# A change to a kernel

A Trainium2 kernel in Tile for eight cores. Each change is traced through the code before it is run; then its result is given, and at the end why.

## The inputs

From the reference program:

~~~python
kernel_name = 'mk_cond_seq_d2_seqx_r4_0ddc69'
~~~

The reference program's inputs, by name, type and shape, before any split over the cores:

~~~text
x: bfloat16 [4, 512, 256]
cond_1024: bfloat16 [4, 256]
L0_cond_ln1_w: bfloat16 [256]
L0_cond_ln1_b: bfloat16 [256]
L0_cond_ln2_w: bfloat16 [256]
L0_cond_ln2_b: bfloat16 [256]
L0_cond_wq: bfloat16 [256, 256]
L0_cond_bq: bfloat16 [256]
L0_cond_wk: bfloat16 [256, 256]
L0_cond_bk: bfloat16 [256]
L0_cond_wv: bfloat16 [256, 256]
L0_cond_bv: bfloat16 [256]
L0_cond_wo: bfloat16 [256, 256]
L0_cond_bo: bfloat16 [256]
L0_cond_wt_attn: bfloat16 [256, 512]
L0_cond_bt_attn: bfloat16 [512]
L0_cond_wt_ffn: bfloat16 [256, 512]
L0_cond_bt_ffn: bfloat16 [512]
L0_cond_w1: bfloat16 [256, 1024]
L0_cond_b1: bfloat16 [1024]
L0_cond_w2: bfloat16 [1024, 256]
L0_cond_b2: bfloat16 [256]
L1_cond_Wm: bfloat16 [256, 1536]
L1_cond_bm: bfloat16 [1536]
L1_cond_Lam_re: bfloat16 [64]
L1_cond_Lam_im: bfloat16 [64]
L1_cond_B_re: bfloat16 [64, 256]
L1_cond_B_im: bfloat16 [64, 256]
L1_cond_C_re: bfloat16 [256, 64]
L1_cond_C_im: bfloat16 [256, 64]
L1_cond_D_diag: bfloat16 [256]
L1_cond_log_step: bfloat16 [64]
L1_cond_Wc: bfloat16 [256, 512]
L1_cond_bc: bfloat16 [512]
L1_cond_W1: bfloat16 [256, 1024]
L1_cond_b1: bfloat16 [1024]
L1_cond_W2: bfloat16 [1024, 256]
L1_cond_b2: bfloat16 [256]
~~~

## The kernel

This version passes the check below.

~~~python
import contextlib
import ml_dtypes
import numpy as np
from concourse import bass, mybir
F32 = mybir.dt.float32
BF = mybir.dt.bfloat16
I32 = mybir.dt.int32
AF = mybir.ActivationFunctionType
ALU = mybir.AluOpType
AX = mybir.AxisListType
ENG = mybir.EngineType
EPS = 1e-5
MAGIC = 12582912.0
TWO_PI = float(2 * np.pi * (1 - 1e-6))
def input_shard_spec():
    return {
        "x": (("core_a", "core_b"), None, None),
        "cond_1024": (("core_a", "core_b"), None),
    }
def _consts():
    c = np.zeros((128, 450), np.float32)
    c[:, 0:128] = np.eye(128)
    for p in range(128):
        c[p, 128 + (p + 64) % 128] = 1.0
    c[0, 256:384] = 1.0
    for h in range(2):
        c[:, 384 + 32 * h:400 + 32 * h] = np.arange(1, 17)
        c[:, 400 + 32 * h:416 + 32 * h] = 16 * np.arange(16) + 256 * h
    c[0:64, 448] = 1.0
    c[64:, 448] = -1.0
    c[:, 449] = 1.0
    return c.astype(ml_dtypes.bfloat16)
def _selector():
    c = np.zeros((8, 2, 4, 128), np.float32)
    for r in range(8):
        c[r, r // 4, r % 4, :] = 1.0
    return c.reshape(8, 1024).astype(ml_dtypes.bfloat16)
def kernel(tc, ins, outs):
    nc = tc.nc
    out = outs[0]
    V, S, G, P = nc.vector, nc.scalar, nc.gpsimd, nc.tensor
    with contextlib.ExitStack() as es:
        sb = es.enter_context(tc.tile_pool(name="sb", bufs=1))
        wk2 = es.enter_context(tc.tile_pool(name="wk2", bufs=2))
        wk4 = es.enter_context(tc.tile_pool(name="wk4", bufs=4))
        PS = bass.MemoryType.PSUM
        pp = es.enter_context(tc.tile_pool(name="pp", bufs=1, space=PS))
        wkp9 = es.enter_context(tc.tile_pool(name="wkp9", bufs=12))
        es.enter_context(tc.manual_schedule())
        def T(name, shape, dtype=F32):
            return sb.tile(shape, dtype, name=name)
        def wview(key):
            return ins[key][:, :].rearrange("(t p) n -> p t n", p=128)
        def rview(key, lo=0, n=None):
            r = ins[key][:] if n is None else ins[key][lo:lo + n]
            return r.rearrange("(o n) -> o n", o=1)
        def chunks(key, lo=0, n=None):
            r = ins[key][:] if n is None else ins[key][lo:lo + n]
            return r.rearrange("(t p) -> t p", p=128)
        cst = T("cst", [128, 450], BF)
        ident = cst[:, 0:128]
        swp = cst[:, 128:256]
        e0 = cst[:, 256:384]
        sg = cst[:, 448:449]
        RC1 = T("RC1", [128, 128], BF)
        RC2 = T("RC2", [128, 128], BF)
        BP = T("BP", [128, 1280], BF)
        SEL = T("SEL", [128, 2, 512], BF)
        BC = T("BC", [128, 2, 128], BF)
        wqp = T("wqp", [128, 2, 16, 32], BF)
        wkp = T("wkp", [128, 2, 16, 32], BF)
        RC0 = T("RC0", [8, 128], BF)
        bS = [pp.tile([128, 512], F32, name=f"bS{i}") for i in range(3)]
        bT = [pp.tile([128, 512], F32, name=f"bT{i}") for i in range(4)]
        bA = pp.tile([128, 512], F32, name="bA")
        QM = T("QM", [128, 4, 256], BF)
        Ms = T("Ms", [128, 8, 128], BF)
        Vau = T("Vau", [128, 4, 16, 17], BF)
        ones1 = T("ones1", [1, 1], BF)
        mhalf = T("mhalf", [128, 2])
        mone = T("mone", [128, 1])
        ebase = T("ebase", [128, 1])
        hsel = T("hsel", [128, 2])
        V.memset(wqp[:], 0.0)
        V.memset(ones1[:], 1.0)
        V.memset(RC1[:], 0.0)
        V.memset(RC1[32:36, :].rearrange("p (j d) -> p j d", d=32)[:, :, 16:17], 1.0)
        V.memset(mhalf[:], -0.5)
        V.memset(RC2[:], 0.0)
        V.memset(wkp[:], 0.0)
        V.memset(ebase[:], float(np.e))
        V.memset(mone[:], -1.0)
        V.memset(hsel[:, 0:1], 0.0)
        V.memset(hsel[:, 1:2], 1.0)
        V.memset(BC[:], 0.0)
        V.memset(BP[:], 0.0)
        x_sb = T("x_sb", [128, 4, 256], BF)
        cond_r = T("cond_r", [1, 256], BF)
        R3 = T("R3", [3, 64], BF)
        wta = T("wta", [128, 2, 512], BF)
        wk_s = T("wk_s", [128, 2, 256], BF)
        wq_s = T("wq_s", [128, 2, 256], BF)
        wv_s = T("wv_s", [128, 2, 256], BF)
        wo_s = T("wo_s", [128, 2, 256], BF)
        wtf = T("wtf", [128, 2, 512], BF)
        Wm_s = T("Wm_s", [128, 2, 1536], BF)
        Wc_s = T("Wc_s", [128, 2, 512], BF)
        w1_s = T("w1_s", [128, 2, 1024], BF)
        w2_s = T("w2_s", [128, 8, 256], BF)
        W1_s = T("W1_s", [128, 2, 1024], BF)
        W2_s = T("W2_s", [128, 8, 256], BF)
        Bst = T("Bst", [128, 256], BF)
        Cst = T("Cst", [128, 2, 3, 64], BF)
        B2_r = T("B2_r", [1, 256], BF)
        cdram = nc.inline_tensor(_consts(), name="cst_tab")
        sdram = nc.inline_tensor(_selector(), name="sel_tab")
        D = nc.sync.dma_start
        Dg = G.dma_start
        def padded(t):
            return t.rearrange("p (j d) -> p j d", d=32)[:, :, 0:16]
        D(out=x_sb[:], in_=ins["x"][0].rearrange("(t p) d -> p t d", p=128))
        S.dma_start(out=cond_r[:], in_=ins["cond_1024"][:, :])
        D(out=cst[:], in_=cdram[:, :])
        D(out=wta[:], in_=wview("L0_cond_wt_attn"))
        Dg(out=RC0[0:4, :], in_=chunks("L0_cond_bt_attn"))
        Dg(out=RC0[4:6, :], in_=chunks("L0_cond_ln1_w"))
        Dg(out=RC0[6:8, :], in_=chunks("L0_cond_ln1_b"))
        for i, key in enumerate(("L1_cond_log_step", "L1_cond_Lam_im", "L1_cond_Lam_re")):
            D(out=R3[i:i + 1, :], in_=rview(key))
        D(out=wk_s[:], in_=wview("L0_cond_wk"))
        D(out=wq_s[:], in_=wview("L0_cond_wq"))
        D(out=padded(RC1[0:4, :]), in_=ins["L0_cond_bq"][:].rearrange("(g j d) -> g j d", g=4, j=4))
        D(out=padded(RC1[32:36, :]), in_=ins["L0_cond_bk"][:].rearrange("(g j d) -> g j d", g=4, j=4))
        D(out=BP[0:1, 0:256], in_=rview("L0_cond_bv"))
        D(out=wv_s[:], in_=wview("L0_cond_wv"))
        D(out=wtf[:], in_=wview("L0_cond_wt_ffn"))
        D(out=Wm_s[:], in_=wview("L1_cond_Wm"))
        D(out=Wc_s[:], in_=wview("L1_cond_Wc"))
        D(out=RC2[18:20, :], in_=chunks("L0_cond_ln2_w"))
        D(out=RC2[20:22, :], in_=chunks("L0_cond_ln2_b"))
        D(out=RC2[22:24, :], in_=chunks("L1_cond_D_diag"))
        D(out=BP[0:1, 768:1024], in_=rview("L1_cond_bm", 1280, 256))
        D(out=W2_s[:], in_=wview("L1_cond_W2"))
        D(out=B2_r[:], in_=rview("L1_cond_b2"))
        D(out=Bst[0:64, :], in_=ins["L1_cond_B_re"][:, :])
        D(out=Bst[64:128, :], in_=ins["L1_cond_B_im"][:, :])
        D(out=Cst[:, :, 0, :], in_=wview("L1_cond_C_re"))
        D(out=Cst[:, :, 1, :], in_=wview("L1_cond_C_im"))
        D(out=wo_s[:], in_=wview("L0_cond_wo"))
        D(out=BP[0:1, 256:512], in_=rview("L0_cond_bo"))
        D(out=w1_s[:], in_=wview("L0_cond_w1"))
        D(out=w2_s[:], in_=wview("L0_cond_w2"))
        D(out=BP[0:1, 512:768], in_=rview("L0_cond_b2"))
        D(out=W1_s[:], in_=wview("L1_cond_W1"))
        D(out=BC[0:8, 1, :], in_=chunks("L1_cond_b1"))
        half_v = V.partition_id() & 1
        G.memset(Ms[:], 0.0)
        half_g = G.partition_id() & 1
        slot = V.partition_id() & 6
        hm = T("hm", [128, 1])
        rv = T("rv", [128, 8, 2])
        evs = [T(f"ev{q}", [128, 8, 256], BF) for q in range(2)]
        yo = [T(f"yo{q}", [128, 256], BF) for q in range(2)]
        cc = es.enter_context(tc.collective(replica_groups=[list(range(8))], shared_outs=[rv[:], evs[0][:], evs[1][:]], sems=3))
        def gts(o, a, s1, op0, s2=None, op1=None, eng=None):
            eng = eng or G
            if op1 is None:
                eng.tensor_scalar(out=o, in0=a, scalar1=s1, scalar2=None, op0=op0)
            else:
                eng.tensor_scalar(out=o, in0=a, scalar1=s1, scalar2=s2, op0=op0, op1=op1)
        def gtt(o, a, b, op, eng=None):
            (eng or G).tensor_tensor(out=o, in0=a, in1=b, op=op)
        mv1 = T("mv1", [128, 4, 2])
        rs1 = T("rs1", [128, 4])
        ve1 = T("ve1", [128, 4])
        xh = T("xh", [128, 4, 256], BF)
        tT = T("tT", [128, 2], BF)
        r0 = T("r0", [128, 8])
        r1 = T("r1", [128, 36])
        wz = wqp[:].rearrange("p a b c -> p (a b c)")
        def warmup(n):
            for _ in range(n):
                P.matmul(bS[2][:], wz[:, 0:128], wz[:, 0:512], start=True, stop=True)
        S.preload_act_table_set("trig_and_small")
        warmup(5)
        for c in range(2):
            P.matmul(bA[:, c:c + 1], cond_r[0:1, c * 128:(c + 1) * 128], ones1[:], start=True, stop=True)
        S.copy(tT[:], bA[:, 0:2])
        warmup(3)
        for b in range(2):
            sts = []
            for t in (2 * b, 2 * b + 1):
                st = wk4.tile([128, 6], F32, name="st")
                V.bn_stats(out=st[:], in_=x_sb[:, t, :])
                sts.append(st)
            for t in (2 * b, 2 * b + 1):
                V.bn_aggr(out=mv1[:, t, :], in_=sts[t % 2][:])
            gts(ve1[:, 2 * b:2 * b + 2], mv1[:, 2 * b:2 * b + 2, 1], EPS, ALU.add, eng=V)
            gtt(rs1[:, 2 * b:2 * b + 2], ve1[:, 2 * b:2 * b + 2], mhalf[:, 0:2], ALU.pow)
        c1p = bT[0]
        for i in range(4):
            for k in range(2):
                P.matmul(c1p[:, i:i + 1], wta[:, k, i * 128:(i + 1) * 128], tT[:, k:k + 1], start=(k == 0), stop=(k == 1))
        P.matmul(bT[2][:, 0:8], RC0[:], cst[0:8, 0:8], start=True, stop=True)
        S.copy(r0[:], bT[2][:, 0:8])
        half_pe = P.partition_id() & 1
        lam = T("lam", [128, 3])
        for o in (0, 64):
            P.matmul(bT[1][o:o + 64, 0:3], R3[:], cst[0:3, 0:3], start=True, stop=True)
        S.copy(lam[:], bT[1][:, 0:3])
        warmup(1)
        tTb = T("tTb", [128, 2, 128], BF)
        md1 = T("md1", [128, 4])
        m1 = T("m1", [128, 4])
        tmp1 = T("tmp1", [128, 2])
        bq4 = T("bq4", [128, 4])
        bkc = r1[:, 32:36]
        dtc = T("dtc", [128, 1])
        th = T("th", [128, 1])
        ph = T("ph", [128, 2, 32])
        phr = T("phr", [128, 2, 32])
        E = T("E", [128, 2, 32])
        cs1 = E[:, :, 0]
        lr, li = lam[:, 2:3], lam[:, 1:2]
        lrc = T("lrc", [128, 1])
        it1 = T("it1", [128, 256])
        gtt(dtc[:], ebase[:], lam[:, 0:1], ALU.pow)
        gts(th[:], li, dtc[:], ALU.mult, float(1.0 / (2 * np.pi)), ALU.mult)
        gts(ph[:, 1, :], cst[:, bass.ds(half_g * 32 + 384, 32)], th[:], ALU.mult)
        gts(ph[:, 0, :], ph[:, 1, :], 0.25, ALU.add)
        gts(phr[:], ph[:], MAGIC, ALU.add, MAGIC, ALU.subtract)
        gtt(ph[:], ph[:], phr[:], ALU.subtract)
        xnT = T("xnT", [128, 2, 512], BF)
        tps_ = [[bS[0], bS[1]], [bT[2], bT[3]]]
        def xhat(b):
            for t in (2 * b, 2 * b + 1):
                V.tensor_scalar(out=xh[:, t, :], in0=x_sb[:, t, :], scalar1=mv1[:, t, 0:1], scalar2=rs1[:, t:t + 1],
                                op0=ALU.subtract, op1=ALU.mult)
                for d in range(2):
                    P.matmul(tps_[b][d][:, (t % 2) * 128:(t % 2 + 1) * 128], xh[:, t, d * 128:(d + 1) * 128], ident, start=True, stop=True)
        def xn_ev(b):
            cs_ = slice(b * 256, b * 256 + 256)
            S.activation(xnT[:, 0, cs_], tps_[b][0][:, 0:256], AF.Identity, scale=m1[:, 0:1], bias=m1[:, 2:3])
            V.tensor_scalar(out=xnT[:, 1, cs_], in0=tps_[b][1][:, 0:256], scalar1=m1[:, 1:2], scalar2=m1[:, 3:4], op0=ALU.mult, op1=ALU.add)
        warmup(1)
        S.copy(wkp[:, :, :, 0:16], wk_s[:].rearrange("p t (h d) -> p t h d", d=16))
        xhat(0)
        V.tensor_tensor(out=md1[:], in0=c1p[:, 0:4], in1=r0[:, 0:4], op=ALU.add)
        V.scalar_tensor_tensor(out=m1[:, 0:2], in0=md1[:, 2:4], scalar=1.0, in1=r0[:, 4:6], op0=ALU.add, op1=ALU.mult)
        V.scalar_tensor_tensor(out=tmp1[:], in0=md1[:, 2:4], scalar=1.0, in1=r0[:, 6:8], op0=ALU.add, op1=ALU.mult)
        V.tensor_tensor(out=m1[:, 2:4], in0=tmp1[:], in1=md1[:, 0:2], op=ALU.add)
        P.matmul(bA[:, 0:36], RC1[:], cst[:, 0:36], start=True, stop=True)
        P.matmul(bS[2][:], ident, x_sb[:, 0:2, :].rearrange("p a b -> p (a b)"), start=True, stop=True)
        xhat(1)
        xn_ev(0)
        S.copy(wqp[:, :, :, 0:16], wq_s[:].rearrange("p t (h d) -> p t h d", d=16))
        xn_ev(1)
        S.copy(r1[:], bA[:, 0:36])
        gts(bq4[:], r1[:, 0:4], 0.25, ALU.mult)
        G.memset(Vau[:, :, :, 16:17], 1.0)
        for _ in range(2):
            P.matmul(bS[2][:], ident, x_sb[:, 0:2, :].rearrange("p a b -> p (a b)"), start=True, stop=True)
        G.memset(QM[:], 0.0)
        G.memset(SEL[:], 0.0)
        Dg(out=RC2[0:4, :], in_=chunks("L0_cond_bt_ffn"))
        Dg(out=RC2[4:14, :], in_=chunks("L1_cond_bm", 0, 1280))
        Dg(out=RC2[14:18, :], in_=chunks("L1_cond_bc"))
        D(out=SEL[0:8, :, :].rearrange("p a b -> p (a b)"), in_=sdram[:, :])
        D(out=BC[0:8, 0, :], in_=chunks("L0_cond_b1"))
        QT = T("QT", [128, 4, 256], BF)
        KA = T("KA", [128, 4, 512], BF)
        QA = T("QA", [128, 8, 128], BF)
        def kproj(g, bank):
            for k in range(2):
                P.matmul(bank[:], wkp[:, k, 4 * g:4 * g + 4, :].rearrange("p h d -> p (h d)"), xnT[:, k, :], start=(k == 0), stop=(k == 1))
        def qproj(g, bank, o=0):
            for k in range(2):
                P.matmul(bank[:, o:o + 256], wqp[:, k, 4 * g:4 * g + 4, :].rearrange("p h d -> p (h d)"),
                         xnT[:, k, bass.ds(half_pe * 256, 256)], start=(k == 0), stop=(k == 1))
        def k_ev(g, bank):
            S.activation(KA[:, g, :], bank[:], AF.Identity, bias=bkc[:, g:g + 1])
        def q_ev(g, bank, o=0, act=False):
            if act:
                S.activation(QT[:, g, :], bank[:, o:o + 256], AF.Identity, scale=0.25, bias=bq4[:, g:g + 1])
                return
            V.tensor_scalar(out=QT[:, g, :], in0=bank[:, o:o + 256], scalar1=0.25, scalar2=bq4[:, g:g + 1], op0=ALU.mult, op1=ALU.add)
        def q_mask(g):
            G.tensor_copy(out=QM[64:96, g, :], in_=QT[64:96, g, :])
        def vproj(tt, bank):
            vp = bank[:].rearrange("p (i n) -> p i n", i=2)
            for i in range(2):
                t = 2 * tt + i
                P.matmul(vp[:, i, :], e0, BP[:, 0:256], start=True, stop=False)
                for k in range(2):
                    P.matmul(vp[:, i, :], xnT[:, k, t * 128:(t + 1) * 128], wv_s[:, k, :], start=False, stop=(k == 1))
        def v_ev(tt, bank):
            S.copy(Vau[:, 2 * tt:2 * tt + 2, :, 0:16], bank[:].rearrange("p (t h d) -> p t h d", t=2, d=16))
        def smm(u, j, full=False):
            if u > 7:
                return
            qt, g = u // 4, u % 4
            sbk = bS[(4 * u + j) % 3]
            if full:
                P.matmul(sbk[:], QM[:, g, qt * 128:(qt + 1) * 128], KA[:, g, :], start=True, stop=True)
            else:
                p = slice(32 * j, 32 * j + 32)
                P.matmul(sbk[:], QT[p, g, qt * 128:(qt + 1) * 128], KA[p, g, :], start=True, stop=True)
        def smax(u, j):
            if u > 7:
                return
            V.tensor_reduce(out=Ms[:, u, 32 * j + 16:32 * j + 17], in_=bS[(4 * u + j) % 3][:], axis=AX.X, op=ALU.max, negate=True)
        def aug(u):
            qt, g = u // 4, u % 4
            qa = bT[0][:, 0:128]
            P.matmul(qa, ident, QT[:, g, qt * 128:(qt + 1) * 128], start=True, stop=False)
            P.matmul(qa, Ms[:, u, :], ident, start=False, stop=True)
            S.copy(QA[:, u, :], qa)
        def sc_mm(u, js):
            g = u % 4
            for k in range(4):
                for j in js:
                    p = slice(32 * j, 32 * j + 32)
                    P.matmul(bT[j][:, k * 128:(k + 1) * 128], KA[p, g, k * 128:(k + 1) * 128], QA[p, u, :], start=True, stop=True)
        def sc_exp(u, js):
            for j in js:
                PT = wkp9.tile([128, 4, 128], BF, name="PT")
                S.activation(PT[:], bT[j][:].rearrange("p (k q) -> p k q", k=4), AF.Exp)
                pts[(u, j)] = PT
        pts = {}
        A = bA[:, 0:476].rearrange("p (h d) -> p h d", d=17)
        def av(u, js):
            g = u % 4
            for j in js:
                h = 4 * g + j
                slot_h = h if u < 4 else 16 + h if u < 7 else j
                PT = pts.pop((u, j))
                for k in range(4):
                    P.matmul(A[:, slot_h, :], PT[:, k, :], Vau[:, k, h, :], start=(k == 0), stop=(k == 3))
        def fill(n):
            for _ in range(n):
                P.matmul(bA[:, 340:476], ident, KA[:, 0, 0:136], start=True, stop=True)
        md = T("md", [128, 18])
        q1 = T("q1", [128, 18])
        m2 = T("m2", [128, 4])
        m4 = T("m4", [128, 4])
        diagG = T("diagG", [128, 2, 128], BF)
        diagD = T("diagD", [128, 2, 128], BF)
        CS = T("CS", [128, 2, 256])
        Crp = T("Crp", [128, 2, 256], BF)
        rc = T("rc", [128, 1])
        BT = T("BT", [128, 2, 256], BF)
        Wc1 = T("Wc1", [128, 256], BF)
        Wc2 = T("Wc2", [128, 256], BF)
        W2g = T("W2g", [128, 8, 256], BF)
        zl = T("zl", [128, 256])
        Pl = T("Pl", [128, 2, 256], BF)
        uT = T("uT", [128, 2, 256], BF)
        Y = [bS[2][:, 0:256], bS[1][:, 0:256]]
        def ln_a(Yt):
            st = wk4.tile([128, 6], F32, name="st")
            V.bn_stats(out=st[:], in_=Yt)
            mv = wk4.tile([128, 2], F32, name="mv")
            V.bn_aggr(out=mv[:], in_=st[:])
            rs = wk4.tile([128, 1], F32, name="rs")
            ve = wk4.tile([128, 1], F32, name="ve")
            gts(ve[:], mv[:, 1:2], EPS, ALU.add, eng=V)
            gtt(rs[:], ve[:], mhalf[:, 0:1], ALU.pow)
            return mv, rs
        def ln_c(Yt, mr, act=False):
            mv, rs = mr
            xc = wk4.tile([128, 256], BF, name="xc")
            if act:
                S.activation(xc[:], Yt, AF.Identity, scale=-1.0, bias=mv[:, 0:1])
                return xc, rs, -1.0
            V.tensor_scalar(out=xc[:], in0=Yt, scalar1=mv[:, 0:1], scalar2=None, op0=ALU.subtract)
            return xc, rs, 1.0
        def ln_b(mr):
            dg = wk4.tile([128, 128], BF, name="dg")
            V.tensor_scalar(out=dg[:], in0=ident, scalar1=mr[1][:], scalar2=mr[2], op0=ALU.mult, op1=ALU.mult)
            return mr[0], dg
        def ln_tr(xd):
            tp = [bS[0][:, 0:128], bA[:, 0:128]]
            for d in range(2):
                P.matmul(tp[d], xd[0][:, d * 128:(d + 1) * 128], xd[1][:], start=True, stop=True)
            return tp
        def fl(n, bank):
            for _ in range(n):
                P.matmul(bank[:, 0:128], ident, KA[:, 0, 0:128], start=True, stop=True)
        def tr_mm(xa, bank):
            tp = bank[:, 0:256].rearrange("p (d q) -> p d q", d=2)
            for d in range(2):
                P.matmul(tp[:, d, :], xa[:, d * 128:(d + 1) * 128], ident, start=True, stop=True)
            return tp
        def tr_ev(tp, dst, scale, bias, act):
            for d in range(2):
                if act and d == 1:
                    S.activation(dst[:, d, :], tp[d], AF.Identity, scale=scale[:, d:d + 1], bias=bias[:, d:d + 1])
                else:
                    V.tensor_scalar(out=dst[:, d, :], in0=tp[d], scalar1=scale[:, d:d + 1], scalar2=bias[:, d:d + 1],
                                    op0=ALU.mult, op1=ALU.add)
        def ffn_pre(lay, q, bank, warm=0):
            for i in range(warm):
                P.matmul(bank[:], ident, KA[:, 0, :], start=True, stop=True)
            P.matmul(bank[:], BC[:, lay, :], SEL[:, q, :], start=True, stop=True)
            return bank[:].rearrange("p (a b) -> p a b", a=4)
        def ffn_up(F, hn, w1, q):
            for i in range(4):
                f = 4 * q + i
                for k in range(2):
                    P.matmul(F[:, i, :], w1[:, k, f * 128:(f + 1) * 128], hn[:, k, :], start=False, stop=(k == 1), skip_group_check=True)
        def gelu(hT, F, q, func):
            S.activation(hT[:, q], F, func)
        def ffn_dn(hT, q, w2, bcol, Yt):
            for i in range(4):
                f = 4 * q + i
                P.matmul(Yt, hT[:, q, i, :], w2[:, f, :], start=False, stop=(f == 7), skip_group_check=True)
        def y_init(qt):
            P.matmul(Y[qt], ident, x_sb[:, bass.ds(half_pe * 2 + qt, 1), :].rearrange("p a b -> p (a b)"), start=True, stop=False)
            P.matmul(Y[qt], e0, BP[:, 256:512], start=False, stop=False)
        def ot_ev(tp, qt):
            oT = wk2.tile([128, 2, 128], BF, name="oT")
            if isinstance(tp, list):
                V.tensor_copy(out=oT[:, 0, :], in_=tp[0])
                S.copy(oT[:, 1, :], tp[1])
            else:
                V.tensor_copy(out=oT[:], in_=tp)
            for k in range(2):
                P.matmul(Y[qt], oT[:, k, :], wo_s[:, k, :], start=False, stop=(k == 1))
        def s5_up(qt, bank):
            qs = slice(qt * 128, (qt + 1) * 128)
            up = bank[:, 0:256].rearrange("p (d q) -> p d q", d=2)
            for i in range(2):
                for k in range(2):
                    P.matmul(up[:, i, :], BT[:, k, i * 128:(i + 1) * 128], uT[:, k, qs], start=(k == 0), stop=(k == 1))
            return up
        def s5_rot(up, qt):
            qs = slice(qt * 128, (qt + 1) * 128)
            t12 = wk2.tile([128, 2, 128], F32, name="t12")
            V.tensor_tensor(out=t12[:], in0=up, in1=CS[:, :, qs], op=ALU.mult)
            return t12
        def s5_w(t12, qt):
            w = wk2.tile([128, 128], F32, name="w")
            gtt(w[:], t12[:, 0, :], t12[:, 1, :], ALU.add, eng=(G if qt == 0 else V))
            return w
        def s5_scan(w, qt):
            qs = slice(qt * 128, (qt + 1) * 128)
            V.tensor_tensor_scan(out=zl[:, qs], data0=rc[:].broadcast_to([128, 128]), data1=w[:],
                                 initial=(0.0 if qt == 0 else zl[:, 127:128]), op0=ALU.mult, op1=ALU.add)
        def s5_diag(qt):
            qs = slice(qt * 128, (qt + 1) * 128)
            for d in range(2):
                P.matmul(Y[qt][:, d * 128:(d + 1) * 128], uT[:, d, qs], diagD[:, d, :], start=False, stop=False, skip_group_check=True)
        def s5_pl(qt):
            qs = slice(qt * 128, (qt + 1) * 128)
            V.tensor_tensor(out=Pl[:, :, qs], in0=CS[:, :, qs],
                            in1=zl[:, qs].rearrange("p (o l) -> p o l", o=1).broadcast_to([128, 2, 128]), op=ALU.mult)
        def s5_out(qt):
            qs = slice(qt * 128, (qt + 1) * 128)
            P.matmul(Y[qt], Pl[:, 0, qs], Wc1[:], start=False, stop=False, skip_group_check=True)
            P.matmul(Y[qt], Pl[:, 1, qs], Wc2[:], start=False, stop=False, skip_group_check=True)
        def pre_exp0():
            S.activation(rc[:], lrc[:], AF.Exp)
        def pre_exp():
            rpow = T("rpow", [128, 256])
            S.activation(rpow[:], it1[:], AF.Exp, scale=lrc[:])
            return rpow
        cr = T("cr", [128, 42])
        r2, c2r = cr[:, 0:24], cr[:, 24:42]
        def pre_cv(ns):
            for n in ns:
                c1 = 500 + n if n < 4 else 472 + n
                W, c0 = (wtf, n * 128) if n < 4 else (Wm_s, (n - 4) * 128) if n < 14 else (Wc_s, (n - 14) * 128)
                for k in range(2):
                    P.matmul(bA[:, c1:c1 + 1], W[:, k, c0:c0 + 128], tT[:, k:k + 1], start=(k == 0), stop=(k == 1))
        def pre_r2():
            P.matmul(bA[:, 476:500], RC2[:], cst[:, 0:24], start=True, stop=True)
        def pre_cols1():
            S.copy(cr[:, 0:28], bA[:, 476:504])
            gtt(md[:, 0:4], c2r[:, 0:4], r2[:, 0:4], ALU.add)
            gts(q1[:, 0:4], md[:, 0:4], 1.0, ALU.add)
            gtt(m2[:, 0:2], q1[:, 2:4], r2[:, 18:20], ALU.mult)
            m2t = T("m2t", [128, 2])
            gtt(m2t[:], q1[:, 2:4], r2[:, 20:22], ALU.mult)
            gtt(m2[:, 2:4], m2t[:], md[:, 0:2], ALU.add)
        def pre_cols2():
            S.copy(cr[:, 28:42], bA[:, 476:490])
            gtt(md[:, 4:18], c2r[:, 4:18], r2[:, 4:18], ALU.add)
            gts(q1[:, 4:18], md[:, 4:18], 1.0, ALU.add)
            for d in range(2):
                gts(diagG[:, d, :], ident, md[:, 8 + d:9 + d], ALU.mult)
        def pre_cols3():
            gtt(m4[:, 0:2], q1[:, 14:16], q1[:, 12:14], ALU.mult)
            m4t = T("m4t", [128, 2])
            gtt(m4t[:], q1[:, 12:14], md[:, 16:18], ALU.mult)
            gtt(m4[:, 2:4], m4t[:], md[:, 10:12], ALU.add)
            gD = T("gD", [128, 2])
            gtt(gD[:], md[:, 8:10], r2[:, 22:24], ALU.mult)
            gD_ref.append(gD)
        gD_ref = []
        def pre_tables_a():
            Ea = E[:, :, 16:32].rearrange("p c (a o) -> p c a o", o=1)
            Eb = E[:, :, 0:16].rearrange("p c (o b) -> p c o b", o=1)
            def ab(ca, cb):
                return Ea[:, ca].broadcast_to([128, 16, 16]), Eb[:, cb].broadcast_to([128, 16, 16])
            tq = T("tq", [128, 4, 256])
            for i, (ca, cb) in enumerate(((0, 0), (1, 1), (1, 0), (0, 1))):
                a, b = ab(ca, cb)
                gtt(tq[:, i, :].rearrange("p (a b) -> p a b", a=16), a, b, ALU.mult)
            gtt(CS[:, 0, :], tq[:, 0, :], tq[:, 1, :], ALU.subtract)
            gtt(CS[:, 1, :], tq[:, 2, :], tq[:, 3, :], ALU.add)
        def pre_rph(rpow):
            rph = T("rph", [128, 256])
            gts(rph[:], rpow[:], hm[:], ALU.mult)
            return rph
        def pre_Crp(rph):
            for i in range(2):
                gtt(Crp[:, i, :], CS[:, i, :], rph[:], ALU.mult)
        def pre_B():
            nr = T("nr", [128, 2])
            gts(nr[:, 0:1], cs1[:, 0:1], rc[:], ALU.mult, -1.0, ALU.add)
            gts(nr[:, 1:2], cs1[:, 1:2], rc[:], ALU.mult)
            den = T("den", [128, 4])
            gtt(den[:, 0:1], lr, lr, ALU.mult)
            gtt(den[:, 1:2], li, li, ALU.mult)
            gtt(den[:, 2:3], den[:, 0:1], den[:, 1:2], ALU.add)
            rden = T("rden", [128, 1])
            gtt(rden[:], den[:, 2:3], mone[:], ALU.pow)
            gg = T("gg", [128, 6])
            gtt(gg[:, 0:1], nr[:, 0:1], lr, ALU.mult)
            gtt(gg[:, 1:2], nr[:, 1:2], li, ALU.mult)
            gtt(gg[:, 0:1], gg[:, 0:1], gg[:, 1:2], ALU.add)
            gtt(gg[:, 2:3], nr[:, 1:2], lr, ALU.mult)
            gtt(gg[:, 3:4], nr[:, 0:1], li, ALU.mult)
            gtt(gg[:, 2:3], gg[:, 2:3], gg[:, 3:4], ALU.subtract)
            gre = T("gre", [128, 1])
            gim = T("gim", [128, 1])
            gtt(gre[:], gg[:, 0:1], rden[:], ALU.mult)
            gtt(gim[:], gg[:, 2:3], rden[:], ALU.mult)
            sgim = T("sgim", [128, 1])
            gtt(sgim[:], gim[:], sg, ALU.mult)
            ngre = T("ngre", [128, 1])
            gts(ngre[:], gre[:], sg, ALU.mult, -1.0, ALU.mult)
            Gb = T("Gb", [128, 256], BF)
            gt1 = T("gt1", [128, 4, 128])
            gts(gt1[:, 0, :], swp, sgim[:], ALU.mult)
            gts(gt1[:, 1, :], swp, ngre[:], ALU.mult)
            gts(gt1[:, 2, :], ident, gre[:], ALU.mult)
            gts(gt1[:, 3, :], ident, gim[:], ALU.mult)
            gtt(Gb[:].rearrange("p (a b) -> p a b", a=2), gt1[:, 0:2, :], gt1[:, 2:4, :], ALU.add)
            Gb_ref.append(Gb)
        Gb_ref = []
        def pre_B2():
            bp = bS[1][:].rearrange("p (d n) -> p d n", d=2)
            for d in range(2):
                P.matmul(bp[:, d, :], Bst[:, d * 128:(d + 1) * 128], Gb_ref[0][:], start=True, stop=True)
            return bp
        def pre_B2b(bp):
            V.tensor_copy(out=BT[:], in_=bp)
        def pre_C():
            sg2 = T("sg2", [128, 1])
            G.tensor_copy(out=Cst[:, :, 2, :], in_=Cst[:, :, 0, :])
            gts(sg2[:], sg, 2.0, ALU.mult)
            return sg2
        def pre_C2a():
            wp = bT[0][:].rearrange("p (d n) -> p d n", d=2)
            for i in range(2):
                for d in range(2):
                    P.matmul(wp[:, i, d * 128:(d + 1) * 128], Cst[:, d, i:i + 2, :].rearrange("p a b -> p (a b)"), diagG[:, d, :], start=True, stop=True)
            return wp
        def pre_C2b(wp, sg2):
            S.activation(Wc1[:], wp[:, 0, :], AF.Copy, scale=sg2[:])
            S.activation(Wc2[:], wp[:, 1, :], AF.Copy, scale=-2.0)
        gf = T("gf", [128, 256], BF)
        def pre_gf():
            gfp = bT[0][:, 256:512]
            P.matmul(gfp, e0, BP[:, 768:1024], start=True, stop=False)
            for k in range(2):
                P.matmul(gfp, tTb[:, k, :], Wm_s[:, k, 1280:1536], start=False, stop=(k == 1))
            return gfp
        def pre_W2(gf, fs):
            for f in fs:
                gtt(W2g[:, f, :], W2_s[:, f, :], gf[:], ALU.mult)
        def pre_b2(gf):
            gtt(BP[0:1, 1024:1280], B2_r[:], gf[0:1, :], ALU.mult)
        kproj(0, bT[0])
        k_ev(0, bT[0])
        qproj(0, bT[1])
        q_ev(0, bT[1])
        kproj(1, bT[2])
        qproj(1, bT[3])
        for j in range(3):
            smm(0, j)
        q_ev(1, bT[3])
        k_ev(1, bT[2])
        S.activation(E[:], ph[:], AF.Sin, scale=TWO_PI)
        S.preload_act_table_set("exp_and_others")
        kproj(2, bA)
        qproj(2, bT[3])
        smax(0, 0)
        smm(0, 3)
        k_ev(2, bA)
        q_ev(2, bT[3], 0, True)
        smax(0, 1)
        vproj(0, bT[0])
        smm(1, 0)
        v_ev(0, bT[0])
        smax(0, 2)
        smm(1, 1)
        qproj(3, bT[3], 256)
        smax(0, 3)
        gtt(lrc[:], lr, dtc[:], ALU.mult)
        G.tensor_copy(out=tTb[:], in_=tT[:].rearrange("p (k o) -> p k o", o=1).broadcast_to([128, 2, 128]))
        for g in range(2):
            q_mask(g)
        G.iota(it1[:], pattern=[[1, 256]], base=1, channel_multiplier=0, allow_small_or_imprecise_dtypes=True)
        rec0 = T("rec0", [128, 16])
        on0 = T("on0", [128, 16, 16], BF)
        CV = {1: range(0, 4), 2: range(4, 7), 3: range(7, 10), 4: range(10, 14), 5: range(14, 18)}
        for u in range(7):
            if u == 1:
                gfp = pre_gf()
            aug(u)
            smm(u + 1, 2, u >= 1)
            if u == 1:
                S.copy(gf[:], gfp)
                pre_exp0()
            if u > 0:
                sc_exp(u - 1, (2, 3))
            if u > 1:
                av(u - 2, (2, 3))
            if u > 0:
                av(u - 1, (0, 1))
            if u == 0:
                q_ev(3, bT[3], 256, True)
                vproj(1, bT[2])
                v_ev(1, bT[2])
            smax(u + 1, 0)
            if u == 0:
                q_mask(2)
                q_mask(3)
            smm(u + 1, 3)
            sc_mm(u, (0, 1))
            smax(u + 1, 1)
            smm(u + 2, 0)
            sc_exp(u, (0, 1))
            smax(u + 1, 2)
            smm(u + 2, 1)
            sc_mm(u, (2, 3))
            smax(u + 1, 3)
            if u == 0:
                kproj(3, bA)
                k_ev(3, bA)
            if u in CV:
                pre_cv(CV[u])
            if u == 1:
                pre_r2()
            if u > 0:
                fill({5: 5, 6: 0}.get(u, 4))
            if u == 0:
                pre_tables_a()
            if u == 1:
                pre_cols1()
                pre_W2(gf, range(8))
                pre_B()
            if u == 5:
                pre_cols2()
        sc_exp(6, (2,))
        V.reciprocal(out=rec0[:], in_=A[:, 0:16, 16])
        V.tensor_copy(out=hm[:], in_=hsel[:, bass.ds(half_v, 1)])
        V.tensor_tensor(out=on0[:], in0=A[:, 0:16, 0:16], in1=rec0[:].rearrange("p (h o) -> p h o", o=1).broadcast_to([128, 16, 16]), op=ALU.mult)
        aug(7)
        sc_exp(6, (3,))
        av(5, (2, 3))
        av(6, (0, 1))
        y_init(0)
        ot0 = tr_mm(on0[:].rearrange("p h d -> p (h d)"), bS[0])
        sc_mm(7, (0, 1))
        sc_exp(7, (0, 1))
        av(6, (2,))
        sc_mm(7, (2, 3))
        sc_exp(7, (2, 3))
        av(6, (3,))
        rec1 = T("rec1", [128, 16])
        on1 = T("on1", [128, 16, 16], BF)
        def norm1(lo, hi):
            a = 16 + lo if lo < 12 else lo - 12
            b = a + hi - lo
            V.reciprocal(out=rec1[:, lo:hi], in_=A[:, a:b, 16])
            V.tensor_tensor(out=on1[:, lo:hi, :], in0=A[:, a:b, 0:16],
                            in1=rec1[:, lo:hi].rearrange("p (h o) -> p h o", o=1).broadcast_to([128, hi - lo, 16]), op=ALU.mult)
        bp = pre_B2()
        ot_ev(ot0, 0)
        norm1(0, 12)
        pre_B2b(bp)
        mr0 = ln_a(Y[0])
        x0 = ln_c(Y[0], mr0)
        rpow = pre_exp()
        S.preload_act_table_set("gelu_and_others")
        F0 = [ffn_pre(0, 0, bT[0])]
        av(7, (0,))
        av(7, (1,))
        F0.append(ffn_pre(0, 1, bT[1]))
        fl(4, bT[2])
        y_init(1)
        av(7, (2,))
        fl(3, bT[2])
        av(7, (3,))
        pre_cols3()
        for d in range(2):
            gts(diagD[:, d, :], ident, gD_ref[0][:, d:d + 1], ALU.mult)
        sg2 = pre_C()
        rph = pre_rph(rpow)
        norm1(12, 16)
        x0 = ln_b(x0)
        P.matmul(Y[0], e0, BP[:, 512:768], start=False, stop=False, skip_group_check=True)
        F1 = [ffn_pre(0, 0, bT[2]), None]
        onf = on1[:].rearrange("p h d -> p (h d)")
        ot1 = tr_mm(onf, bT[3])
        hn0 = wk2.tile([128, 2, 128], BF, name="hn")
        tp = ln_tr(x0)
        ot_ev(ot1, 1)
        F1[1] = ffn_pre(0, 1, bT[3])
        tr_ev(tp, hn0, m2[:, 0:2], m2[:, 2:4], True)
        ffn_up(F0[0], hn0, w1_s, 0)
        hT0 = wk2.tile([128, 2, 4, 128], BF, name="hT")
        gelu(hT0, F0[0], 0, AF.Gelu)
        ffn_up(F0[1], hn0, w1_s, 1)
        gelu(hT0, F0[1], 1, AF.Gelu)
        mr1 = ln_a(Y[1])
        pre_Crp(rph)
        x1 = ln_c(Y[1], mr1)
        P.matmul(Y[1], e0, BP[:, 512:768], start=False, stop=False, skip_group_check=True)
        ffn_dn(hT0, 0, w2_s, 512, Y[0])
        x1 = ln_b(x1)
        hn1 = wk2.tile([128, 2, 128], BF, name="hn")
        tp = ln_tr(x1)
        ffn_dn(hT0, 1, w2_s, 512, Y[0])
        tr_ev(tp, hn1, m2[:, 0:2], m2[:, 2:4], True)
        mr0 = ln_a(Y[0])
        xb0 = ln_c(Y[0], mr0)
        fl(6, bT[0])
        hT1 = wk2.tile([128, 2, 4, 128], BF, name="hT")
        for q in range(2):
            ffn_up(F1[q], hn1, w1_s, q)
            gelu(hT1, F1[q], q, AF.Gelu)
        xb0 = ln_b(xb0)
        tp = ln_tr(xb0)
        tr_ev(tp, uT[:, :, 0:128], q1[:, 6:8], md[:, 4:6], True)
        ffn_dn(hT1, 0, w2_s, 512, Y[1])
        ffn_dn(hT1, 1, w2_s, 512, Y[1])
        up0 = s5_up(0, bT[1])
        wp = pre_C2a()
        pre_C2b(wp, sg2)
        t12 = s5_rot(up0, 0)
        w0 = s5_w(t12, 0)
        s5_diag(0)
        mr1 = ln_a(Y[1])
        pre_b2(gf)
        xb1 = ln_c(Y[1], mr1)
        s5_scan(w0, 0)
        fl(16, bT[1])
        xb1 = ln_b(xb1)
        tp = ln_tr(xb1)
        tr_ev(tp, uT[:, :, 128:256], q1[:, 6:8], md[:, 4:6], True)
        s5_pl(0)
        S.preload_act_table_set("gelu_apprx_tanh_and_others")
        up1 = s5_up(1, bT[0])
        s5_out(0)
        s5_diag(1)
        t12 = s5_rot(up1, 1)
        s5_scan(s5_w(t12, 1), 1)
        fl(18, bT[1])
        zin = T("zin", [128, 1])
        Pc = T("Pc", [128, 2, 256], BF)
        cc.remote_dma_broadcast_einops(rv[:], zl[:, 254:256], remote_sem=cc.sems[0], repeat="R p f -> S p R f")
        s5_pl(1)
        s5_out(1)
        F = [[None, None], [None, None]]
        fl(8, bT[1])
        cc.wait_inc(cc.sems[0], 16, acquire=[rv[:]])
        V.tensor_copy(out=zin[:], in_=rv[:, bass.ds(slot, 1), 1:2].rearrange("p a b -> p (a b)"))
        for qt in range(2):
            qs = slice(qt * 128, (qt + 1) * 128)
            V.tensor_scalar(out=Pc[:, :, qs], in0=Crp[:, :, qs], scalar1=zin[:], scalar2=None, op0=ALU.mult)
        mrs = []
        for qt in range(2):
            qs = slice(qt * 128, (qt + 1) * 128)
            P.matmul(Y[qt], Pc[:, 0, qs], Wc1[:], start=False, stop=False, skip_group_check=True)
            P.matmul(Y[qt], Pc[:, 1, qs], Wc2[:], start=False, stop=True, skip_group_check=True)
            mrs.append(ln_c(Y[qt], ln_a(Y[qt]), True))
            if qt == 1:
                x0 = ln_b(mrs[0])
        hT = [wk2.tile([128, 2, 4, 128], BF, name="hT") for _ in range(2)]
        F[0][0] = ffn_pre(1, 0, bT[0])
        F[1][0] = ffn_pre(1, 0, bT[2])
        fl(6, bT[1])
        F[0][1] = ffn_pre(1, 1, bT[1])
        fl(4, bT[3])
        hns = [wk2.tile([128, 2, 128], BF, name="hn") for _ in range(2)]
        tp = ln_tr(x0)
        tr_ev(tp, hns[0], m4[:, 0:2], m4[:, 2:4], True)
        x1 = ln_b(mrs[1])
        for qt in range(2):
            P.matmul(Y[qt], e0, BP[:, 1024:1280], start=False, stop=False, skip_group_check=True)
        F[1][1] = ffn_pre(1, 1, bT[3])
        ffn_up(F[0][0], hns[0], W1_s, 0)
        tp = ln_tr(x1)
        tr_ev(tp, hns[1], m4[:, 0:2], m4[:, 2:4], True)
        gelu(hT[0], F[0][0], 0, AF.Gelu_apprx_tanh)
        ffn_up(F[0][1], hns[0], W1_s, 1)
        gelu(hT[0], F[0][1], 1, AF.Gelu_apprx_tanh)
        ffn_up(F[1][0], hns[1], W1_s, 0)
        gelu(hT[1], F[1][0], 0, AF.Gelu_apprx_tanh)
        ffn_up(F[1][1], hns[1], W1_s, 1)
        gelu(hT[1], F[1][1], 1, AF.Gelu_apprx_tanh)
        ffn_dn(hT[0], 0, W2g, 1024, Y[0])
        ffn_dn(hT[0], 1, W2g, 1024, Y[0])
        ffn_dn(hT[1], 0, W2g, 1024, Y[1])
        ffn_dn(hT[1], 1, W2g, 1024, Y[1])
        of = out[:, :, :].rearrange("b l d -> (b l) d").rearrange("(r t p) d -> p t r d", r=8, t=2)
        for qt in range(2):
            V.tensor_copy(out=yo[qt][:], in_=Y[qt])
            cc.remote_dma_broadcast_einops(evs[qt][:], yo[qt][:], remote_sem=cc.sems[1 + qt], repeat="R p f -> S p R f")
        for qt in range(2):
            cc.wait_inc(cc.sems[1 + qt], 16, acquire=[evs[qt][:]])
            nc.sync.dma_start(out=of[:, qt, :, :], in_=evs[qt][:])
~~~

## The check

Each version is built for the chip and then run in the instruction-level simulator with its race detector on. The run must end, and the outputs must be finite and agree with the reference within bounds. A version can fail by a data race, a semaphore race, a deadlock, NaN or inf, wrong values, a read of memory that it has not written, or a refusal by the build. The simulator fills memory that was never written with NaN and refuses most reads of bytes that still belong to an earlier tile. Tile gives a tile its slot at its first write; tiles of one tag take their slots in the order in which the code first writes them, while other ready work may be reordered; a deadlock over slots is found when the kernel is built. The race detector takes semaphore waits and drains, with what follows from them, as order. Queue order serves between TensorE's matmuls and transposes, except in the row-tile case below; on another engine it does not order a compute instruction's write after an earlier compute instruction's read, whatever the distance. It also counts as data races, when nothing orders them, two engines on one PSUM bank and 32-partition quadrant, reads included; two matmuls from different row tiles of one tiling mode into one bank and quadrant; and two Pool instructions in which different Q7 cores both read or both write the same 16 partitions, the cores being counted from each operand's start partition. A wait on an engine's compute instruction covers its earlier compute instructions. Most reads of SBUF or PSUM bytes last written under another tensor's name are refused, padding included.

## Change 1, to the kernel above

~~~diff
--- before.py
+++ after.py
@@ -619,17 +619,23 @@
         for u in range(7):
             if u == 1:
                 gfp = pre_gf()
+            if u > 1:
+                av(u - 2, (2, 3))
+            smm(u + 1, 2, u >= 1)
             aug(u)
-            smm(u + 1, 2, u >= 1)
             if u == 1:
                 S.copy(gf[:], gfp)
                 pre_exp0()
             if u > 0:
                 sc_exp(u - 1, (2, 3))
-            if u > 1:
-                av(u - 2, (2, 3))
             if u > 0:
                 av(u - 1, (0, 1))
+            if u in CV:
+                pre_cv(CV[u])
+            if u == 1:
+                pre_r2()
+            if u > 0:
+                fill({4: 5, 5: 5}.get(u, 4))
             if u == 0:
                 q_ev(3, bT[3], 256, True)
                 vproj(1, bT[2])
@@ -650,12 +656,6 @@
             if u == 0:
                 kproj(3, bA)
                 k_ev(3, bA)
-            if u in CV:
-                pre_cv(CV[u])
-            if u == 1:
-                pre_r2()
-            if u > 0:
-                fill({5: 5, 6: 0}.get(u, 4))
             if u == 0:
                 pre_tables_a()
             if u == 1:
~~~

### Trace

1. The diff, in order.
- Loop head: `av(u - 2, (2, 3))` moves before `aug(u)`. It touches bank `bA` and the `PT` tiles.
- `smm(u + 1, 2, u >= 1)` moves before `aug(u)`. It touches a `bS` bank, `QT`/`QM` and `KA`.
- `pre_cv`, `pre_r2` and `fill` move from after the `sc_mm`/`smax` block to right after `av(u - 1, (0, 1))`. They touch `bA` columns 476:504 and 340:476.
- The fill table changes from `{5: 5, 6: 0}` to `{4: 5, 5: 5}`, default 4.

2. Is a `PT` popped before it exists? At u=2, `av(0, (2, 3))` needs `pts[(0, 2)]` and `pts[(0, 3)]`, made by `sc_exp(0, (2, 3))` in trip 1. At u=6, `av(4, (2, 3))` needs those made in trip 5. The earlier read only shortens the life of the tiles, and 12 slots remain. This closes.

3. Does the earlier `smm(u + 1, 2)` overwrite scores not yet reduced? Its bank index is (4u+6)%3, last filled by score index 4u+3, which is `smm(u, 3)`. Its reader is `smax(u, 3)`, written in trip u-1, or before the loop for u=0. Trip 0: index 6, bank 0, previous index 3, already read by `smax(0, 3)`. At u=6, `smm(7, 2, True)` reads `QM[:, 3]`, filled by `q_mask(3)` in trip 0. This closes, with Tile supplying the semaphores between TensorE and VectorE.

4. Does `aug(u)` suffer from its later place? It writes `bT[0][:, 0:128]`; the two moved items write `bA` and `bS`. At u=1, `gfp` in `bT[0][:, 256:512]` is complete before `aug(1)` starts, and a start clears bits, not data. `S.copy(gf[:], gfp)` still comes before `sc_mm(1, (0, 1))`. This closes.

5. Do the moved `pre_cv` and `pre_r2` break a read? Trip 1 writes columns 500..503 and 476:500, then `pre_cols1()` reads 476:504 at the end of trip 1. Trip 2 writes n=4..6 at columns 476..478, after that read. Trip 5 ends with n=14..17 at 486..489, then `pre_cols2()` reads 476:490. Each start clears `bA`'s bits, but the `av` groups run start to stop without another group inside. This closes.

6. What does `fill` overwrite? `bA[:, 340:476]` is slots 20 to 27, as 340 = 20·17. `av` uses slots 0..15 for u<4, and `16 + h` for u=4, 5, 6: 16..19, 20..23, 24..27. Trip 1 fills 4 after `av(0, (0, 1))` wrote slots 0 and 1, so nothing is lost. Trip 4 fills 5 after `av(3, (0, 1))`; trip 5 fills 5 after `av(4, (0, 1))` wrote slots 16 and 17. None overlaps a live slot.

7. Trip 6: the table has no key 6, so `.get(u, 4)` gives 4, where the passing code gave 0. Just before it, `av(5, (0, 1))` writes heads 4 and 5, slots 20 and 21, columns 340:374. Then four matmuls with `start=True` write 340:476 with `ident` times `KA[:, 0, 0:136]`. Queue order on TensorE makes this overwrite happen after the sums.

8. Is it repaired before use? After the loop `av(5, (2, 3))` writes slots 22 and 23, `av(6, ...)` writes 24..27, and `av(7, ...)` writes 0..3. Slots 20 and 21 are never rewritten. `norm1(0, 12)` reads `A[:, 16:28, 16]` and `A[:, 16:28, 0:16]`, including both.

9. Which values are there? Slot 20's column 16 is `KA[:, 0, 16]`; slot 21's is `KA[:, 0, 33]`. `KA` rows are head blocks of 32. `wkp` is zeroed and only `0:16` is filled. `RC1[32:36]` is zero except bias columns 0:16 of each block and 1.0 at column 16. So rows 17..31 of each block have zero weights and zero bias: `KA` is exactly 0 there at every column. On partition 17 the denominator is 0 and all 16 numerators are 0.

10. `V.reciprocal(out=rec1[:, lo:hi], ...)` therefore takes 1/0, which is inf in IEEE arithmetic; the Trainium skill does not say what the engine gives. `on1` is then 0·inf, NaN. `tr_mm(onf, bT[3])` and `ot_ev(ot1, 1)` carry it into `Y[1]` and on to the output.

11. The accesses in trip 6 are ordered: TensorE against itself with full rows, and VectorE after a Tile wait. No race or wait cycle appears. The overwrite is certain on every schedule; inf at `rec1` is met first, and merely wrong finite values would follow only if the reciprocal of zero were clamped. Inf or NaN is the forecast.

Verdict before the run: it produces NaN or inf (chance of passing: 2 in 100).

### Result

The version produced NaN or inf.

~~~text
concourse.bass_interp.WorkerFailure: Worker process crashed during simulation: 1 (exit code 1), 2 (exit code 1), 3 (exit code 1), 4 (exit code 1), 5 (exit code 1), 6 (exit code 1), 7 (exit code 1), 8 (exit code 1)
Worker 1 raised bass_rust.NonfiniteError: rec1_922 has 1920 nonfinite elements, 7.8125%
(The other workers' errors are in this exception's `raised`, and on stderr.)
~~~

## Trying a fix

Steps 7 to 10 found it, from the dropped key 6. `rec1` is read broadcast as 128 x 12 x 16 = 24576 elements; zero denominators in two slots on 60 partitions (rows 17..31 of four blocks) give 2 x 60 x 16 = 1920, which is 7.8125%.

~~~diff
--- before.py
+++ after.py
@@ -636,5 +636,5 @@
                 pre_r2()
             if u > 0:
-                fill({4: 5, 5: 5}.get(u, 4))
+                fill({4: 5, 5: 5, 6: 0}.get(u, 4))
             if u == 0:
                 q_ev(3, bT[3], 256, True)
~~~

With 0 fills in trip 6, nothing writes columns 340:476 after `av(5, (0, 1))`, so slots 20 and 21 keep their sums. Trips 1 to 5 fill only before those slots are used. The moved score matmuls still follow `smax(u, 3)`, and `pre_cols1()` and `pre_cols2()` still follow their columns. No tile is added. A hidden ordering fault is the small remaining risk; a pass is expected. Chance of passing: 95 in 100.

The patched version passed the check.

The pass confirms that `6: 0` is enough and that the moved blocks hold; the patched version was not run on a chip. The patch cures the fault and gives up trip 6's four filler matmuls. A fill before `av(u - 1, (0, 1))` in that trip would be another place. The forecast's "nothing writes columns 340:476" is false: `av(5, (2, 3))` and `av(6, ...)` still write 374:476, the slots of their own heads.

## Why change 1 failed

The deciding rule comes from the Trainium skill's page on PSUM: the first matmul of a group overwrites what it writes, and TensorE's writes land in issue order. A filler with `start=True` is therefore harmless only before the sums in its columns, or after their last read, and with no group open in its bank and quadrants. The passing kernel was protected by the entry `6: 0`; in trips 1 to 5 slots 20 to 27 hold no sums yet.

On a chip (not run) the same overwrite would destroy the sums of heads 4 and 5 on every row, so the harm does not rest on the checker, nor on what the reciprocal gives for 0.

The trace in hindsight. The forecast before the run was right. Step 7 decided it, and steps 8 to 10 carried it to `rec1`, the tile the message names. The result settles step 10's doubt for the simulator: its reciprocal of zero is nonfinite. The later NaN in `on1` was not seen, since the run stopped at `rec1`. The patched version's pass agrees with steps 2 to 6, as it keeps the moved blocks.

To carry over. When filler matmuls move or their per-trip count table is edited, check each trip, including keys that fall to the default, against the PSUM columns that already hold finished sums awaiting a read.
